# A change to a kernel

A Trainium2 kernel in raw Bass. Each change is traced through the code before it is run; then its result is given, and at the end why.

## The inputs

From the reference program:

~~~python
kernel_name = 'mk_flamingo_gated_d2_seqx_r8_3fdc34'
~~~

The reference program's inputs, by name, type and shape:

~~~text
x: float32 [4, 256, 256]
itok_BxS_13_99985: int32 [4, 256]
ctx_2048: float32 [4, 256, 256]
mask_BxSxS2_ff0: float32 [4, 256, 256]
g_xattn: float32 [2]
g_ffn: float32 [2]
L0_ffn_w_gate: float32 [1024, 256]
L0_ffn_w_up: float32 [1024, 256]
L0_ffn_w_down: float32 [256, 1024]
L1_xattn_wq: float32 [256, 256]
L1_xattn_bq: float32 [256]
L1_xattn_wk: float32 [256, 256]
L1_xattn_bk: float32 [256]
L1_xattn_wv: float32 [256, 256]
L1_xattn_bv: float32 [256]
L1_xattn_wo: float32 [256, 256]
L1_xattn_bo: float32 [256]
L1_ffn_positions: int32 [2, 128]
L1_ffn_ln1_w: float32 [256]
L1_ffn_ln2_w: float32 [256]
L1_ffn_q_w: float32 [3072, 256]
L1_ffn_kv_w: float32 [4160, 256]
L1_ffn_o_w: float32 [256, 2048]
L1_ffn_gate_w: float32 [16, 256]
L1_ffn_w1: float32 [16, 352, 256]
L1_ffn_w2: float32 [16, 256, 176]
L1_ffn_sh_gu_w: float32 [704, 256]
L1_ffn_sh_down_w: float32 [256, 352]
~~~

## The kernel

This version passes the check below. Parts that the changes do not touch are left out, as marked.

~~~python
import concourse.bass as bass
from concourse import mybir
from contextlib import ExitStack
P = 128
B, S, D = 4, 256, 256
T = B * S // P
TB = S // P
C = D // P
E0 = 4
VOCAB = 12500
F0 = 1024
FC = F0 // P
XH, XD = 16, 16
XG = 4
XA = XG * XD + XG
NH, HD, QHD = 16, 128, 192
# ... lines 17 to 19 left out
CH = -(-(E1 * I1 + SHI) // P)
LAST = E1 * I1 + SHI - (CH - 1) * P
# ... lines 22 to 24 left out
SCALE = float(QHD) ** -0.5
XSCALE, WSCALE, QSCALE, HSCALE = 2.0 ** 6, 2.0 ** 8, 2.0 ** 6, 2.0 ** 2
# ... lines 27 to 34 stand in the diff
    with ctx:
        def sb(name, shape, dt=f32):
            return ctx.enter_context(nc.sbuf_tensor(name, shape, dt))
        def sem(name):
            return ctx.enter_context(nc.semaphore(name))
        xs = sb("xs", [P, T, D])
        ctxT_sb = sb("ctxT_sb", [P, C, B * S])
        hid = sb("hid", [P, T, D])
        armK = sb("armK", [P, 16384])
# ... lines 44 to 51 stand in the diff
        thB = temps[:, 1024:2048].rearrange("p (j n) -> p j n", j=2)
        pB = temps[:, 2048:3072]
        qB = temps[:, 3072:3584].bitcast(bf16)
        qTB = temps[:, 3584:4096].bitcast(bf16).rearrange("p (c n) -> p c n", c=FC)
# ... lines 56 to 63 stand in the diff
        scores = armR[:, 0:8192].rearrange("p (r h s) -> p r h s", r=2, h=XH)
        vaug = armR[:, 8192:8192 + T * XH * XA].rearrange("p (t h a) -> p t h a", t=T, h=XH)
        probT = armR[:, 16896:20992].rearrange("p (h l n) -> p h l n", h=XH, l=TB)
        wraw = armR[:, 0:6144].rearrange("p (k n) -> p k n", k=3)
        xw = armR[:, 18944:20992].rearrange("p (k c n) -> p k c n", k=4, c=C)
# ... lines 69 to 72 left out
        SB = (4, 7)
# ... lines 74 to 103 left out
        qk = armW[:, 0:1024].bitcast(fp16).rearrange("p (r k n) -> p r k n", r=2, k=2)
        probD = armW[:, 1024:1792].rearrange("p (r n) -> p r n", r=2)
        probDT = armW[:, 1792:2560].rearrange("p (r n) -> p r n", r=2)
        thE = armW[:, 0:1024].rearrange("p (r n) -> p r n", r=2)
# ... lines 108 to 117 stand in the diff
        qb = sb("qb", [P, 2, D], bf16)
        qTb = sb("qTb", [P, 2, C, P], bf16)
        bqb, bvb, bob = sb("bqb", [P, D]), sb("bvb", [P, D]), sb("bob", [P, D])
        swb = sb("swb", [P, 4, P])
        xwb, xwT = (xw8[:, C * D * k:C * D * k + C * D].bitcast(bf16).rearrange("p (k c n) -> p k c n", k=2, c=C)
                    for k in range(2))
        gw = sb("gw", [P, C, E1])
        tok_i = sb("tok_i", [P, T], mybir.dt.int32)
        tok = sb("tok", [P, T])
        ge = sb("ge", [P, 3, T])
# ... lines 128 to 134 stand in the diff
                JOB[key] = len(JOB)
        ask(("A", 0), ("A", 1))
# ... lines 137 to 154 left out
        wsum, wsc, thr = sb("wsum", [P, 3]), sb("wsc", [P, 3]), sb("thr", [P, 6])
# ... lines 156 to 159 left out
        rdC = sb("rdC", [P, XH])
        mxD, nmD, rsD, riD = (sb(n, [P, 2, 2]) for n in ("mxD", "nmD", "rsD", "riD"))
        lg = sb("lg", [P, 2, 8, E1])
        lw = sb("lw", [P, 2, 3 * E1], bf16)
        wqo = hid[:, 0:4, :].rearrange("p (k c) n -> p k c n", k=2)
        diag = hid[:, 4:6, :].rearrange("p a (i n) -> p (a i) n", i=2)
# ... lines 166 to 180 stand in the diff
            sem("a_" + n) for n in "h hTp hTs z zsel th gu guTp guTs y x1".split())
        b_xq, b_xqTp, b_xqTs, b_gu, b_th, b_p, b_q, b_qTp, b_qTs, b_d, b_x2 = (
            sem("b_" + n) for n in "xq xqTp xqTs gu th p q qTp qTs d x2".split())
        (c_xq, c_xqTp, c_xqTs, c_qp, c_q, c_qTp, c_qTs, c_s, c_sm, c_nm, c_p, c_pTp, c_pTs, c_pv, c_pvs, c_oT, c_o,
         c_oqTp, c_oqTs, c_op, c_x3) = (
            sem("c_" + n) for n in "xq xqTp xqTs qp q qTp qTs s sm nm p pTp pTs pv pvs oT o oqTp oqTs op x3".split())
        (d_h, d_xn, d_vo, d_vofree, d_qkp, d_qs, d_s, d_sm, d_nm, d_e, d_p, d_pTp, d_pTs, d_a, d_as) = (
            sem("d_" + n) for n in "h xn vo vofree qkp qs s sm nm e p pTp pTs a as".split())
        (e_x2, e_x2Tp, e_x2Ts, e_lg, e_lgs, e_ex, e_w, e_wTp, e_wTs, e_gu, e_wb, e_th, e_gud, e_act, e_dn, e_acc, e_yT,
         e_yt, e_out, e_prod, e_hi) = (
            sem("e_" + n) for n in "x2 x2Tp x2Ts lg lgs ex w wTp wTs gu wb th gud act dn acc yT yt out prod hi".split())
        w_hi, w_lo, d_xT2, d_qh, d_ah, trib_ready, d_op, d_added = (sem(n) for n in "w_hi w_lo d_xT2 d_qh d_ah trib_ready d_op d_added".split())
# ... lines 193 to 226 left out
        def misc_plan():
            uses = [("Th", 0)]
            for i in range(FRONT):
                for kind, t in (("TxB", i - 1), ("TqB", i - 2), ("Tg", i), ("To", i - 5), ("Dn", i - 2), ("Toq", i - 5),
                                ("Th", i + 1), ("op", i - 5), ("TxC", i - 2), ("qp", i - 2), ("TqC", i - 2)):
                    if 0 <= t < T:
                        uses.append((kind, t))
            for n, use in enumerate(uses):
                MISC[use] = n
# ... lines 236 to 241 stand in the diff
        @block.sync
# ... lines 243 to 250 stand in the diff
            sp.dma_start(tri[:, :], tri_d).then_inc(ld["tri"], 16)
            for i in range(2):
                sp.dma_start(maskt[:, i, :], mask[i]).then_inc(ld_mask[i], 16)
# ... lines 254 to 260 stand in the diff
            sp.wait_ge(c_pv, XG * T)
            sp.dma_start(armR[:, 16896:20992], vwT).then_inc(ld["vw"], 16)
            sp.wait_ge(c_x3, T)
            sp.dma_start(armK[:, 9216:12288], owT[:, 0:3 * PIECE]).then_inc(ld["ow"], 16)
            sp.dma_start(sel, sel_d).then_inc(ld["sel"], 16)
            for k, (lo, hi) in enumerate(LOADS):
                if k == 1:
                    sp.wait_ge(w_lo, SPLIT["v", PIECES - 1] + 1)
                    sp.dma_start(raw_piece("o", PIECES - 1), owT[:, 3 * PIECE:4 * PIECE]).then_inc(ld["ow_last"], 16)
                    sp.wait_ge(w_lo, SPLIT["o", PIECES - 1] + 1)
                    sp.wait_ge(d_vo, VO["V", B - 1, NV - 1] + 1)
                if k == 2:
                    sp.wait_ge(d_a, B * NH)
                sp.dma_start(armR[:, place[lo]:place[lo] + WCH * (hi - lo)],
                             w_moe[:, WCH * lo:WCH * hi]).then_inc(ld_moe[k], 16)
            for t in range(T):
                sp.wait_ge(e_out, t + 1)
                sp.dma_start(out[:, t, :], xs[:, t, :]).then_inc(st_out, 16)
            sp.wait_ge(st_out, 16 * T)
        @block.gpsimd
        def _(pool):
# ... lines 282 to 289 stand in the diff
                if k == 1:
                    nc.gpsimd.memset(vaug[:, :, :, :], 0.0).then_inc(vaug_zero, 1)
                    pool.wait_ge(vaug_zero, 1)
# ... lines 293 to 308 stand in the diff
            def run(ins):
                steps[0] += 1
# ... lines 311 to 313 left out
            def step(ins):
                run(ins)
                settle()
            V = nc.vector
            def ln_stats(job, src, eps):
                job = JOB[job]
                step(V.bn_stats(st[:, :], src))
                step(V.bn_aggr(mv[:, job, :], st[:, :]))
                V.tensor_scalar(powin[:, job:job + 1], mv[:, job, 1:2], eps, None, ALU.add).then_inc(pow_in, 1)
            def ln_norm(job, src, dst):
# ... lines 324 to 331 stand in the diff
            dve.wait_ge(ld["tok"], 16)
            step(V.tensor_copy(tok[:, :], tok_i[:, :]))
            for e in range(1, E0):
                run(V.tensor_scalar(ge[:, e - 1, :], tok[:, :], float(e * (VOCAB // E0)), None, ALU.is_ge))
            settle()
            run(V.tensor_scalar(em[:, 0, :], ge[:, 0, :], -1.0, 1.0, ALU.mult, ALU.add))
            run(V.tensor_tensor(em[:, 1, :], ge[:, 0, :], ge[:, 1, :], ALU.subtract))
            run(V.tensor_tensor(em[:, 2, :], ge[:, 1, :], ge[:, 2, :], ALU.subtract))
            run(V.tensor_copy(em[:, 3, :], ge[:, 2, :]))
            settle()
# ... lines 342 to 355 stand in the diff
                dve.wait_ge(ld["wqo"], 32)
                rows4 = [wqo[:, k, c, :] for k in range(2) for c in range(C)]
                for i, w in enumerate(rows4):
# ... lines 359 to 362 left out
                for i, w in enumerate(rows4):
                    V.tensor_scalar(diag[:, i, :], ident[:, :], xwc[:, i, 1:2], None, ALU.mult).then_inc(diag_ready, 1)
                    run(V.tensor_scalar(w, w, xwc[:, i, 2:3], MAGIC, ALU.mult, ALU.add))
                settle()
                for i, w in enumerate(rows4):
# ... lines 368 to 374 stand in the diff
            def ternary(k):
                dst = (gub[:, 0, :, :], gub[:, 1, :, :], dnb[:, :, :])[k].rearrange("p c n -> p (c n)")
                step(V.tensor_scalar(dst, wraw[:, k, :], thr[:, 3 + k:4 + k], None, ALU.is_lt))
                V.scalar_tensor_tensor(dst, wraw[:, k, :], thr[:, k:k + 1], dst, ALU.is_gt,
# ... lines 379 to 386 stand in the diff
                    dve.wait_ge(a_hTp, t)
                ln_norm(("A", t), xs[:, t, :], hbuf[:, 0, :]).then_inc(a_h, 1)
# ... lines 389 to 401 left out
            def x1(t):
# ... lines 403 to 431 left out
            def b_quant(t):
# ... lines 433 to 443 left out
                V.tensor_scalar(qB, pB, MAGIC, None, ALU.subtract).then_inc(b_q, 1)
            def b_back(t):
                dve.wait_ge(b_d, t + 1)
                V.scalar_tensor_tensor(xs[:, t, :], bank[misc_bank("Dn", t)][:, 0:D], cb[:, t, 0:1], xs[:, t, :],
                                       ALU.mult, ALU.add).then_inc(b_x2, 1)
            def c_front(t):
# ... lines 450 to 452 left out
                if t >= 1:
                    dve.wait_ge(c_qTp, t)
# ... lines 455 to 459 left out
            def c_query(t):
                dve.wait_ge(c_qp, t + 1)
                dve.wait_ge(c_xq, t + 1)
# ... lines 463 to 469 stand in the diff
                    if t >= 2:
                        dve.wait_ge(c_pTp, T * (t - 1))
                dve.wait_ge(c_s, T * t + k + 1)
# ... lines 473 to 478 left out
                if k % 2 == 1:
                    dve.wait_ge(c_sm, XH * t + 2 * k + 2)
                    V.tensor_scalar(nmC[:, t % 2, 2 * k - 2:2 * k + 2], mxC[:, t % 2, 2 * k - 2:2 * k + 2], -1.0,
                                    None, ALU.mult).then_inc(c_nm, 1)
            def c_out(t):
# ... lines 484 to 492 left out
                quant_round(obuf, cc[:, t, 4:8], oq[:, :]).then_inc(c_o, 1)
            def c_back(t):
# ... lines 495 to 498 left out
                V.scalar_tensor_tensor(xs[:, t, :], obuf, tg[:, 1:2], xs[:, t, :], ALU.mult,
                                       ALU.add).then_inc(c_x3, 1)
            def d_stats(t):
                ln_stats(("D", t), xs[:, t, :], 1e-5)
            def d_square(t):
# ... lines 504 to 513 left out
                V.tensor_scalar(powin[:, j:j + 1], mv[:, j, 1:2], 1e-6, None, ALU.add).then_inc(pow_in, 1)
            def d_scale(t):
                j = JOB["R", t]
                dve.wait_ge(pow_out, j + 1)
                V.tensor_scalar(hbuf[:, t % TB, :], hid[:, t, :], rstd[:, j:j + 1], None, ALU.mult).then_inc(d_xn, 1)
            def vo_read(key):
# ... lines 520 to 525 left out
                if kind in "TX":
                    if n == 0:
                        dve.wait_ge(ld["ln"], 32)
# ... lines 529 to 533 left out
                    full, hi, lo = (a[:, :, P * t:P * t + P] for a in (ctxT_sb, xT2[:, 0], xT2[:, 1]))
                    step(V.tensor_scalar(hi, full, XSCALE, None, ALU.mult))
                    V.scalar_tensor_tensor(lo, full, XSCALE, hi, ALU.mult, ALU.subtract).then_inc(d_xT2, 1)
# ... lines 537 to 540 left out
                elif kind == "G":
                    L = lg[:, u, :, :]
                    step(V.tensor_reduce(L[:, 0, 8:9], bank[p][:, 0:E1], AX.X, ALU.max, negate=True))
                    V.tensor_scalar(L[:, 1, :], bank[p][:, 0:E1], L[:, 0, 8:9], None, ALU.add).then_inc(d_vofree, 1)
                else:
                    dve.wait_ge(e_w, t + 1)
                    dve.wait_ge(ld["sel"], 16)
                    dve.wait_ge(d_vo, n + 1)
                    V.tensor_copy(wTb[:, P * t:P * t + P], halfs(p)[0:3 * E1, 0:P]).then_inc(d_vofree, 1)
            def split_lo(kind, n):
                w = split_piece(kind, n)
                dve.wait_ge(w_hi, SPLIT[kind, n] + 1)
                V.scalar_tensor_tensor(w[:, 1, :], raw_piece(kind, n), WSCALE, w[:, 0, :], ALU.mult,
                                       ALU.subtract).then_inc(w_lo, 1)
            int8_weights()
            for i in range(FRONT):
                a, g, m, s, o = (0 <= i - n < T for n in (0, 1, 2, 3, 5))
                if a:
# ... lines 559 to 574 stand in the diff
                    for u in range(TB):
# ... lines 576 to 583 stand in the diff
                if i + 1 < T:
                    a_norm(i + 1)
# ... lines 586 to 588 left out
                    ternary(1)
                if a:
# ... lines 591 to 614 stand in the diff
                    b_quant(i - 1)
                if i == 1:
                    ternary(2)
# ... lines 618 to 623 stand in the diff
                    ln_stats(("A", i + 2), xs[:, i + 2, :], 1e-5)
                if i == FRONT - 3:
                    for stage in (d_stats, d_square, d_scale):
                        for u in range(TB):
                            stage(u)
# ... lines 629 to 643 left out
            def d_qk_lo(g):
                dve.wait_ge(d_qh, g + 1)
                V.scalar_tensor_tensor(qk[:, g % 2, 1, :], bank[g % 2][:, :], QSCALE / (XSCALE * WSCALE),
                                       qk[:, g % 2, 0, :], ALU.mult, ALU.subtract).then_inc(d_qs, 1)
            def d_attn_lo(g):
                dve.wait_ge(d_ah, g + 1)
                V.scalar_tensor_tensor(attnT[:, g % 2, 1, :], bank[5][:, 0:S], QSCALE, attnT[:, g % 2, 0, :],
                                       ALU.mult, ALU.subtract).then_inc(d_as, 1)
# ... lines 652 to 658 left out
            def e_square(t):
# ... lines 660 to 664 left out
                V.tensor_scalar(powin[:, j:j + 1], mv[:, j, 1:2], 1e-6, None, ALU.add).then_inc(pow_in, 1)
# ... lines 666 to 696 left out
            dve.wait_ge(ld["tri"], 16)
            V.tensor_copy(trib[:, :], tri[:, :]).then_inc(trib_ready, 1)
            G = B * NH
            for i in range(STEPS):
# ... lines 701 to 720 left out
                for u in range(TB):
                    before, after = TB * (b - 1) + u, TB * (b + 1) + u
# ... lines 723 to 730 left out
            for n in range(2 * CH):
                half, c = divmod(n, CH)
                r, rows = n % 2, P if c < CH - 1 else LAST
# ... lines 734 to 736 left out
                if c < ROUTED:
                    V.tensor_tensor(g, g, bank[2 * r + 1][0:rows, :], ALU.mult).then_inc(e_gud, 1)
                    dve.wait_ge(e_gud, n + 1)
                    dve.wait_ge(e_wb, half * ROUTED + c + 1)
# ... lines 741 to 755 left out
                V.tensor_tensor(actE[0:rows, r, 1, :], g, actE[0:rows, r, 0, :], ALU.subtract).then_inc(e_act, 1)
            for t in range(T):
                dve.wait_ge(e_yt, t + 1)
                step(V.scalar_tensor_tensor(hid[:, t, :], bank[t % 2][:, 0:D], YSCALE, hid[:, t, :], ALU.mult, ALU.add))
                V.scalar_tensor_tensor(xs[:, t, :], hid[:, t, :], tg[:, 3:4], xs[:, t, :], ALU.mult,
                                       ALU.add).then_inc(e_out, 1)
# ... lines 762 to 771 stand in the diff
            act.wait_ge(ld["gates"], 16)
            A.activation(tg[:, :], gcol[:, :], ACT.Tanh).then_inc(tg_ready, 1)
            def copy(dst, src, s):
                A.copy(dst, src).then_inc(s, 1)
# ... lines 776 to 780 left out
            def a_tanh(t):
# ... lines 782 to 784 left out
                A.activation(ubuf, zbuf, ACT.Tanh, scale=0.5).then_inc(a_th, 1)
# ... lines 786 to 795 left out
            def b_tanh(t, j):
# ... lines 797 to 801 left out
                A.activation(thB[:, j, :], bank[0][:, :], ACT.Tanh, scale=cb[:, t, 3:4]).then_inc(b_th, 1)
# ... lines 803 to 807 left out
            def c_xT(t):
# ... lines 809 to 811 left out
                copy(qTb[:, 1, :, :], halfs(misc_bank("TxC", t))[:, 0:D], c_xqTs)
            def c_qT(t):
# ... lines 814 to 820 stand in the diff
                    sc = scores[:, t % 2, h, :]
                    ins = A.activation(sc, sc, ACT.Exp, bias=nmC[:, t % 2, h:h + 1])
                ins.then_inc(c_p, 1)
            def c_pT(t, n):
                act.wait_ge(c_pTp, T * t + n + 1)
                if t >= 1:
                    act.wait_ge(c_pv, XG * (t - 1) + n // 2 + 1)
                copy(probT[:, 2 * n:2 * n + 2, :, :], bank[5][:, :], c_pTs)
            def c_oT_(t):
                act.wait_ge(c_pv, XG * (t + 1))
                if t >= 1:
                    act.wait_ge(c_oT, t)
                copy(oT_sb[:, :, :], bank[6][0:XA, :], c_pvs)
            def c_oqT(t):
                act.wait_ge(c_oqTp, t + 1)
# ... lines 836 to 848 stand in the diff
                    if k:
                        act.wait_ge(wabs_ready, k)
                    A.activation(armR[:, 6144:8192], wraw[:, k, :], ACT.Abs,
                                 accum_out=wsum[:, k:k + 1]).then_inc(wabs_ready, 1)
            def split_hi(kind, n):
                for k, (lo, hi) in enumerate(LOADS):
                    if (kind, n) == ("moe", lo):
                        act.wait_ge(ld_moe[k], 16)
                if kind in "kqv" and n == 0:
                    act.wait_ge(ld[kind + "w"], 16)
# ... lines 859 to 865 stand in the diff
                    act.wait_ge(d_vo, VO["V", B - 1, TB - 1] + 1)
                if SPLIT[kind, n]:
                    act.wait_ge(w_lo, SPLIT[kind, n])
# ... lines 869 to 875 stand in the diff
                    b_xT(i - 1)
                if a:
                    a_tanh(i)
                if i == 0:
                    magnitudes()
                if r:
# ... lines 882 to 893 stand in the diff
                    c_exp(i - 3, 0)
                if o:
                    c_oqT(i - 5)
                if r:
# ... lines 898 to 903 stand in the diff
                if m:
                    c_xT(i - 2)
# ... lines 906 to 929 left out
            def route_exp(b):
                for u in range(TB):
                    act.wait_ge(d_vofree, VO["G", b, u] + 1)
                    A.activation(lg[:, u, 1, :], lg[:, u, 1, :], ACT.Exp).then_inc(e_ex, 1)
            G = B * NH
            act.wait_ge(ternary_ready, 3)
            for i in range(STEPS):
                b, h = divmod(i, NH)
                if 4 <= i < G + 4:
# ... lines 939 to 942 left out
                    A.activation(attnT[:, g % 2, 0, :], bank[5][:, 0:S], ACT.Copy, scale=QSCALE).then_inc(d_ah, 1)
# ... lines 944 to 972 left out
            for n in range(2 * CH):
                half, c = divmod(n, CH)
                r, rows = n % 2, P if c < CH - 1 else LAST
# ... lines 976 to 984 left out
                if c < ROUTED:
                    act.wait_ge(e_prod, half * ROUTED + c + 1)
# ... lines 987 to 990 left out
                copy(actE[0:rows, r, 0, :], thE[0:rows, r, :], e_hi)
                if c == CH - 1:
                    act.wait_ge(e_dn, n + 1)
                    for k in range(C):
                        copy(ctxT_sb[:, k, 512 * half:512 * half + 512], bank[6 + k][:, :], e_yT)
        @block.tensor
# ... lines 997 to 1021 stand in the diff
                if n >= 2:
                    before, tile = MISC_USES[n - 2]
                    pe.wait_ge(READER[before], tile + 1)
                return misc_bank(kind, t)
            def transposes(p, src, n, identity, done):
                for c in range(n):
                    last = Tr(p[:, P * c:P * c + P], src[:, P * c:P * c + P], identity)
                last.then_inc(done, 1)
# ... lines 1030 to 1091 left out
            def c_project(t):
# ... lines 1093 to 1095 left out
                pe.wait_ge(swb_ready, 3)
                for i in range(C):
                    last = M(bank[p][:, 0:D], qTb[:, 1, i, :], xwT[:, 0, i, :], start=i == 0, stop=i == C - 1)
                last.then_inc(c_qp, 1)
# ... lines 1100 to 1116 stand in the diff
                if m >= 1:
                    pe.wait_ge(c_pTs, m)
                for i in range(4):
                    h, l = 2 * n + i // 2, i % 2
                    last = Tr(bank[5][:, P * i:P * i + P], scores[:, t % 2, h, P * l:P * l + P], ident[:, :])
                last.then_inc(c_pTp, 1)
            def c_pv_(t, g):
                pe.wait_ge(c_pTs, T * t + 2 * g + 2)
                if t == 0 and g == 0:
                    pe.wait_ge(v_ready, XG * T)
# ... lines 1127 to 1150 left out
            def vo_make(key):
# ... lines 1152 to 1164 left out
                elif kind == "G":
                    pe.wait_ge(d_vofree, VO["X", b, u] + 1)
                    pe.wait_ge(ld["gw"], 16)
# ... lines 1168 to 1183 left out
            def d_qk(g):
# ... lines 1185 to 1193 left out
                for k, kind in enumerate("qk"):
                    for i in range(C):
                        for m, (w_, x_) in enumerate(PARTS):
                            last = M(bank[g % 2][:, S * k:S * k + S],
                                     split_piece(kind, q)[:, w_, 512 * i + HD * at:512 * i + HD * at + HD],
# ... lines 1199 to 1205 stand in the diff
                a, g, m, s, r, o = (0 <= i - n < T for n in range(6))
# ... lines 1207 to 1222 stand in the diff
                    b_tq(i - 2)
                unit(0)
# ... lines 1225 to 1232 left out
                if m:
                    b_down(i - 2)
# ... lines 1235 to 1241 stand in the diff
                            for n in range(C):
                                at = 512 * k + D * n + P * c
# ... lines 1244 to 1261 left out
                unit(4)
                if i == 1:
# ... lines 1264 to 1270 stand in the diff
                unit(5)
# ... lines 1272 to 1279 left out
            def d_score(g):
# ... lines 1281 to 1292 left out
                M(s[:, 2 * P:3 * P], identb[:, :], trib[:, :], start=False, stop=True).then_inc(d_s, 1)
# ... lines 1294 to 1309 left out
            def d_project(g):
# ... lines 1311 to 1315 left out
                if g == 0:
                    pe.wait_ge(c_sm, XH * T)
# ... lines 1318 to 1343 left out
            def e_down(n):
                half, c = divmod(n, CH)
                r, rows = n % 2, P if c < CH - 1 else LAST
                pe.wait_ge(e_act, n + 1)
                if n == 0:
                    pe.wait_ge(d_added, B)
# ... lines 1350 to 1357 left out
            for n in range(2 * CH):
                half, c = divmod(n, CH)
                r, rows = n % 2, P if c < CH - 1 else LAST
# ... lines 1361 to 1364 left out
                if n == 0:
                    pe.wait_ge(ld["sel"], 16)
# ... lines 1367 to 1398 left out
def kernel(**inputs):
# ... lines 1400 to 1403 left out
    def tiles(a):
        a = a.reshape(-1, P, a.shape[-1])
        return np.ascontiguousarray(a.transpose(1, 0, 2))
    def rows(v):
        return np.ascontiguousarray(np.broadcast_to(v.reshape(1, -1), (P, v.size)))
    def flat(a):
        return np.ascontiguousarray(a.reshape(P, -1))
    def pieces(w):
# ... lines 1412 to 1418 stand in the diff
    w1, w2 = g["L1_ffn_w1"], g["L1_ffn_w2"]
    sgu, sdn = g["L1_ffn_sh_gu_w"], g["L1_ffn_sh_down_w"]
    pad = np.zeros((CH * P - E1 * I1 - SHI, D), np.float32)
    up = np.concatenate([w1[:, I1:, :].reshape(-1, D), sgu[SHI:], pad])
    gate = np.concatenate([w1[:, :I1, :].reshape(-1, D), sgu[:SHI], pad])
    down = np.concatenate([w2.transpose(0, 2, 1).reshape(-1, D), sdn.T, pad])
# ... lines 1425 to 1428 left out
    qw = g["L1_ffn_q_w"].reshape(NH, QHD, D)[:, :HD, :].reshape(NH * HD, D)
    kv = g["L1_ffn_kv_w"]
    arrays = {
        "x": tiles(g["x"].reshape(-1, D)),
        "itok": np.ascontiguousarray(g["itok_BxS_13_99985"].reshape(T, P).T),
        "ctxT": tiles(g["ctx_2048"].reshape(-1, D).T),
        "mask": np.ascontiguousarray(g["mask_BxSxS2_ff0"].reshape(T, P, S)),
        "gates": rows(np.concatenate([g["g_xattn"], g["g_ffn"]])),
        "w_gate": flat(tiles(g["L0_ffn_w_gate"].T)),
# ... lines 1438 to 1448 stand in the diff
        "ln2c": np.ascontiguousarray(g["L1_ffn_ln2_w"].reshape(C, P).T),
        "qwT": pieces(qw),
        "kwT": pieces(kv[:NH * HD]),
        "vwT": pieces(kv[NH * HD:2 * NH * HD]),
# ... lines 1453 to 1459 stand in the diff
    for n, a in arrays.items():
        aps[n] = nc.dram_tensor("in_" + n, a.shape, mybir.dt.from_np(a.dtype), kind="ExternalInput").ap()
    aps["sel_d"] = aps["sel_d"].bitcast(mybir.dt.bfloat16)
    out = nc.dram_tensor("out_y", (P, T, D), mybir.dt.float32, kind="ExternalOutput").ap()
    flamingo(nc, out=out, **aps)
# ... lines 1465 to 1467 left out
~~~

## The check

Each version is built for the chip and then run in the instruction-level simulator with its race detector on. The run must end, and the outputs must be finite and agree with the reference within bounds. A version can fail by a data race, a semaphore race, a deadlock, NaN or inf, wrong values, a read of memory that it has not written, or a refusal by the build. The simulator fills memory that was never written with NaN and refuses most reads of bytes that still belong to an earlier tile.

## Change 1, to the kernel above

~~~diff
--- before.py
+++ after.py
@@ -27,8 +27,8 @@
 ASCALE = HSCALE / (WSCALE * XSCALE) ** 2
 YSCALE = 0.5 / (HSCALE * WSCALE)
 AHEAD = 4
-def flamingo(nc, x, itok, ctxT, mask, gates, w_gate, w_up, w_down, wq, wkT, wvT, wo, bq, bkc, bv, bo,
-             ln1c, ln2c, qwT, kwT, vwT, owT, gate_wT, w_moe, ident_d, tri_d, headmask_d, sel_d, out):
+def flamingo(nc, x, itok, ctxT, mask, gates, w_gate, w_up, w_down, wq, wkT, wvT, wo, bq, bk, bv, bo,
+             ln1c, ln2c, qwT, kwT, vwT, owT, gate_wT, w_moe, ident_d, tri_d, sel_d, out):
     f32, bf16, fp16 = mybir.dt.float32, mybir.dt.bfloat16, mybir.dt.float16
     ALU, ACT, AX = mybir.AluOpType, mybir.ActivationFunctionType, mybir.AxisListType
     ctx = ExitStack()
@@ -44,8 +44,10 @@
         armR = sb("armR", [P, 20992])
         armW = sb("armW", [P, 3072])
         xw8 = sb("xw8", [P, 4 * C * D // 2])
-        keysm = armK[:, 0:8192].rearrange("p (b c h s) -> p b c h s", b=2, c=C, h=8)
-        kraw = armK[:, 8192:10240].rearrange("p (c n) -> p c n", c=C)
+        keysT = armK[:, 4096:8192].bitcast(fp16).rearrange("p (b k n) -> p b k n", b=B, k=XH // 2)
+        bkb = armK[:, 8192:8448]
+        stage = armK[:, 9216:10240].bitcast(fp16).rearrange("p (w n) -> p w n", w=2)
+        kstage, qstage = stage[:, 0, :], stage[:, 1, :]
         temps = armK[:, 10240:16384]
         zbuf, ubuf, gubuf = (temps[:, 256 * i:256 * i + 256] for i in range(3))
         obuf = temps[:, 768:1024]
@@ -56,8 +58,8 @@
         oT_sb = temps[0:XA, 4096:4608].rearrange("p (g n) -> p g n", g=XG)
         oq = temps[:, 4608:4736].bitcast(bf16)
         oqT = temps[:, 4736:4864].bitcast(bf16).rearrange("p (c n) -> p c n", c=C)
-        qTC = temps[:, 4864:5376].rearrange("p (r c n) -> p r c n", r=2, c=C)
-        guT = temps[:, 5376:5632].rearrange("p (c n) -> p c n", c=C)
+        qTC = temps[:, 4864:5888].bitcast(fp16).rearrange("p (r k n) -> p r k n", r=2, k=XH // 2)
+        guT = temps[:, 5888:6144].rearrange("p (c n) -> p c n", c=C)
         sel = armK[0:3 * E1, 14336:14336 + ROUTED * P // 2].bitcast(bf16)
         wTb = armK[0:3 * E1, 15744:15744 + T * P // 2].bitcast(bf16)
         xT2 = armK[:, 12288:14336].bitcast(fp16).rearrange("p (k c n) -> p k c n", k=2, c=C)
@@ -108,10 +110,10 @@
         actE = armW[:, 1024:2048].bitcast(fp16).rearrange("p (r k n) -> p r k n", r=2, k=2)
         ident = sb("ident", [P, P])
         identb = sb("identb", [P, P], bf16)
+        identh = sb("identh", [P, P], fp16)
         ones = sb("ones", [P, P])
         tri = sb("tri", [P, P])
         trib = sb("trib", [P, P], bf16)
-        headmask = sb("headmask", [P, 8])
         maskt = sb("maskt", [P, 2, S])
         hbuf = sb("hbuf", [P, 3, D])
         hT = sb("hT", [P, C, P])
@@ -128,7 +130,7 @@
         em = sb("em", [P, E0, T])
         ey = sb("ey", [P, E0, T])
         gcol, tg = sb("gcol", [P, 4]), sb("tg", [P, 4])
-        bk_sb, ln1_sb, ln2_sb = sb("bk_sb", [P, C]), sb("ln1_sb", [P, C]), sb("ln2_sb", [P, C])
+        ln1_sb, ln2_sb = sb("ln1_sb", [P, C]), sb("ln2_sb", [P, C])
         JOB = {}
         def ask(*keys):
             for key in keys:
@@ -166,15 +168,15 @@
         bank = [ctx.enter_context(nc.psum_tensor(f"bank{i}", [P, 512], f32)) for i in range(8)]
         def halfs(i):
             return bank[i][:, :].bitcast(bf16)
-        names = ("x0 x1 tok gates ctx wkv consts raw biases wqo cols tri ln gw sel qw kw vw ow ow_last").split()
+        names = ("x0 x1 tok gates ctx wkv consts raw biases wqo tri ln gw sel qw kw vw ow ow_last").split()
         ld = {n: sem("ld_" + n) for n in names}
         ld_mask = [sem(f"ld_mask{i}") for i in range(2)]
         ld_moe = [sem(f"ld_moe{i}") for i in range(len(LOADS))]
         st_out = sem("st_out")
         vec_step, pow_in, pow_out = sem("vec_step"), sem("pow_in"), sem("pow_out")
-        (identb_ready, tg_ready, ones_ready, vaug_zero, kproj, kraw_ready, keysm_ready, vproj, v_ready, wabs_ready,
+        (identb_ready, tg_ready, ones_ready, vaug_zero, kproj, keys_staged, keys_T, keysT_ready, stage_zero, vproj, v_ready, wabs_ready,
          wsum_ready, ternary_ready, xwb_ready, xwT_psum, xwT_ready, diag_ready, swb_psum, swb_ready) = (
-            sem(n) for n in ("identb_ready tg_ready ones_ready vaug_zero kproj kraw_ready keysm_ready vproj v_ready "
+            sem(n) for n in ("identb_ready tg_ready ones_ready vaug_zero kproj keys_staged keys_T keysT_ready stage_zero vproj v_ready "
                              "wabs_ready wsum_ready ternary_ready xwb_ready xwT_psum xwT_ready diag_ready swb_psum "
                              "swb_ready").split())
         a_h, a_hTp, a_hTs, a_z, a_zsel, a_th, a_gu, a_guTp, a_guTs, a_y, a_x1 = (
@@ -236,6 +238,10 @@
             return uses
         FRONT = T + 5
         MISC_USES = misc_plan()
+        KV = {}
+        for i, tiles in ((1, range(0, 3)), (2, range(3, 6)), (3, range(6, 8))):
+            for k, item in enumerate([("K", t) for t in tiles] + [("V", t) for t in tiles]):
+                KV[i, k] = item
         def misc_bank(kind, t):
             return 2 + MISC[kind, t] % 2
         block = ctx.enter_context(nc.Block())
@@ -243,8 +249,8 @@
         def _(sp):
             sp.dma_start(xs[:, 0:2, :], x[:, 0:2, :]).then_inc(ld["x0"], 16)
             sp.dma_start(ctxT_sb[:, :, :], ctxT).then_inc(ld["ctx"], 16)
-            sp.dma_start(xw[:, 0:2, :, :], wkT).then_inc(ld["wkv"], 16)
-            sp.dma_start(xw[:, 2, :, :], wvT).then_inc(ld["wkv"], 16)
+            sp.dma_start(xw[:, 0, :, :], wkT).then_inc(ld["wkv"], 16)
+            sp.dma_start(xw[:, 1, :, :], wvT).then_inc(ld["wkv"], 16)
             for k, w in enumerate((w_gate, w_up, w_down)):
                 sp.dma_start(wraw[:, k, :], w).then_inc(ld["raw"], 16)
             sp.dma_start(xs[:, 2:T, :], x[:, 2:T, :]).then_inc(ld["x1"], 16)
@@ -254,7 +260,6 @@
             for t in range(2, T):
                 sp.wait_ge(c_sm, XH * (t - 1))
                 sp.dma_start(maskt[:, t % 2, :], mask[t]).then_inc(ld_mask[t % 2], 16)
-            sp.wait_ge(c_s, T * (T - TB))
             sp.dma_start(armK[:, 0:4096], kwT).then_inc(ld["kw"], 16)
             sp.wait_ge(c_s, T * T)
             sp.dma_start(armK[:, 4096:8192], qwT).then_inc(ld["qw"], 16)
@@ -282,8 +287,7 @@
             nc.gpsimd.memset(nhalf[:, :], -0.5).then_inc(ones_ready, 1)
             nc.gpsimd.memset(ones[:, :], 1.0).then_inc(ones_ready, 1)
             pool.wait_ge(ones_ready, 2)
-            keys_at = {2: (0, 0), 3: (0, 1), 4: (1, 0), 5: (1, 1), JOB["C", 3]: (2, 0), JOB["B", 5]: (2, 1),
-                       JOB["C", 5]: (3, 0), JOB["B", 7]: (3, 1)}
+            nc.gpsimd.memset(armK[:, 9216:10240], 0.0).then_inc(stage_zero, 1)
             for k in range(JOBS):
                 pool.wait_ge(pow_in, k + 1)
                 nc.gpsimd.tensor_tensor(rstd[:, k:k + 1], powin[:, k:k + 1], nhalf[:, :], ALU.pow).then_inc(pow_out, 1)
@@ -293,16 +297,6 @@
                     for j in range(XG):
                         v = vaug.rearrange("p t (g j) a -> p t g j a", j=XG)[:, :, :, j, XG * XD + j:XG * XD + j + 1]
                         nc.gpsimd.memset(v, 1.0).then_inc(vaug_zero, 1)
-                if k in keys_at:
-                    b, c = keys_at[k]
-                    pool.wait_ge(kraw_ready, 2 * C)
-                    if k == 2:
-                        pool.wait_ge(ld["consts"], 32)
-                    if b >= 2:
-                        pool.wait_ge(c_s, T * TB * (b - 1))
-                    nc.gpsimd.tensor_tensor(
-                        keysm[:, b % 2, c, :, :], kraw[:, c, None, S * b:S * b + S].broadcast_to([P, 8, S]),
-                        headmask[:, :, None].broadcast_to([P, 8, S]), ALU.mult).then_inc(keysm_ready, 1)
         @block.vector
         def _(dve):
             steps = [0]
@@ -324,8 +318,9 @@
                 job = JOB[job]
                 dve.wait_ge(pow_out, job + 1)
                 return V.tensor_scalar(dst, src, mv[:, job, 0:1], rstd[:, job:job + 1], ALU.subtract, ALU.mult)
-            dve.wait_ge(ld["consts"], 32)
+            dve.wait_ge(ld["consts"], 16)
             V.tensor_copy(identb[:, :], ident[:, :]).then_inc(identb_ready, 1)
+            V.tensor_copy(identh[:, :], ident[:, :]).then_inc(identb_ready, 1)
             dve.wait_ge(ld["x0"], 16)
             ln_stats(("A", 0), xs[:, 0, :], 1e-5)
             ln_stats(("A", 1), xs[:, 1, :], 1e-5)
@@ -342,14 +337,28 @@
             dve.wait_ge(tg_ready, 1)
             step(V.tensor_scalar(ey[:, :, :], em[:, :, :], tg[:, 0:1], 0.5, ALU.mult, ALU.mult))
             ln_norm(("A", 0), xs[:, 0, :], hbuf[:, 0, :]).then_inc(a_h, 1)
+            def stacked(rows, stage, hi, lo):
+                rows = rows.rearrange("p (h d) -> p h d", d=XD)
+                s = stage.rearrange("p (h k d) -> p h k d", h=XH, d=XD)
+                step(V.tensor_copy(s[:, :, hi, :], rows[:, :, None, :].broadcast_to([P, XH, 2, XD])))
+                return V.tensor_tensor(s[:, :, lo, :], rows, s[:, :, 0, :], ALU.subtract)
+            def keys(t):
+                if t == 0:
+                    dve.wait_ge(ld["biases"], 64)
+                    dve.wait_ge(stage_zero, 1)
+                dve.wait_ge(kproj, t + 1)
+                step(V.tensor_tensor(obuf, bank[6][:, 0:D], bkb, ALU.add))
+                if t:
+                    dve.wait_ge(keys_T, t)
+                stacked(obuf, kstage, slice(0, 3, 2), 1).then_inc(keys_staged, 1)
             def values(t):
                 if t == 0:
                     dve.wait_ge(vaug_zero, 1 + XG)
-                    dve.wait_ge(ld["biases"], 48)
+                    dve.wait_ge(ld["biases"], 64)
                 dve.wait_ge(vproj, t + 1)
                 for j in range(XG):
                     o = vaug[:, t, :, :].rearrange("p (g j) a -> p g j a", j=XG)[:, :, j, XD * j:XD * j + XD]
-                    i0 = bank[6 + t % 2][:, 0:D].rearrange("p (g j d) -> p g j d", j=XG, d=XD)[:, :, j, :]
+                    i0 = bank[6][:, 0:D].rearrange("p (g j d) -> p g j d", j=XG, d=XD)[:, :, j, :]
                     i1 = bvb[:, :].rearrange("p (g j d) -> p g j d", j=XG, d=XD)[:, :, j, :]
                     V.tensor_tensor(o, i0, i1, ALU.add).then_inc(v_ready, 1)
             def int8_weights():
@@ -368,7 +377,7 @@
                     V.tensor_scalar(xwb[:, i // C, i % C, :], w, MAGIC, None, ALU.subtract).then_inc(xwb_ready, 1)
             def ternary_scales():
                 dve.wait_ge(wsum_ready, 1)
-                step(V.tensor_scalar(wsc[:, :], bank[5][:, 0:3], 1.0 / (F0 * D), 1e-5, ALU.mult, ALU.add))
+                step(V.tensor_scalar(wsc[:, :], bank[7][:, 0:3], 1.0 / (F0 * D), 1e-5, ALU.mult, ALU.add))
                 run(V.tensor_scalar(thr[:, 0:3], wsc[:, :], 0.5, None, ALU.mult))
                 run(V.tensor_scalar(thr[:, 3:6], wsc[:, :], -0.5, None, ALU.mult))
                 settle()
@@ -379,8 +388,8 @@
                                        ALU.subtract).then_inc(ternary_ready, 1)
             def int8_scales():
                 dve.wait_ge(swb_psum, 1)
-                V.tensor_scalar(swb[:, 0:2, :], bank[5][:, 0:256], 0.25, None, ALU.mult).then_inc(swb_ready, 1)
-                V.tensor_copy(swb[:, 2:4, :], bank[5][:, 256:512]).then_inc(swb_ready, 1)
+                V.tensor_scalar(swb[:, 0:2, :], bank[7][:, 0:256], 0.25, None, ALU.mult).then_inc(swb_ready, 1)
+                V.tensor_copy(swb[:, 2:4, :], bank[7][:, 256:512]).then_inc(swb_ready, 1)
                 V.tensor_scalar(bqb[:, :], bqb[:, :], 0.25, None, ALU.mult).then_inc(swb_ready, 1)
             def a_norm(t):
                 if t >= 1:
@@ -463,7 +472,10 @@
                 h = hbuf[:, 2, :]
                 step(V.scalar_tensor_tensor(h, bank[misc_bank("qp", t)][:, 0:D], cc[:, t, 1:2],
                                             swb[:, 0:2, :].rearrange("p a n -> p (a n)"), ALU.mult, ALU.mult))
-                V.tensor_tensor(h, h, bqb[:, :], ALU.add).then_inc(c_q, 1)
+                step(V.tensor_tensor(h, h, bqb[:, :], ALU.add))
+                if t >= 1:
+                    dve.wait_ge(c_qTp, t)
+                stacked(h, qstage, slice(0, 2), 2).then_inc(c_q, 1)
             def c_scores(t, k):
                 if k == 0:
                     dve.wait_ge(ld_mask[t % 2], 16 * (t // 2 + 1))
@@ -559,16 +571,16 @@
                     zsel(i)
                 if s:
                     c_scores(i - 3, 0)
-                if i in (1, 2):
-                    values(T // 2 * (i - 1) + 0)
+                if (i, 0) in KV:
+                    (keys if KV[i, 0][0] == "K" else values)(KV[i, 0][1])
                 if a:
                     a_gated(i)
                 if g:
                     b_hidden(i - 1, 0)
                 if s:
                     c_scores(i - 3, 1)
-                if i in (1, 2):
-                    values(T // 2 * (i - 1) + 1)
+                if (i, 1) in KV:
+                    (keys if KV[i, 1][0] == "K" else values)(KV[i, 1][1])
                 if o:
                     c_out(i - 5)
                 if i == FRONT - 1:
@@ -576,8 +588,8 @@
                         vo_read(("T", 0, u))
                 if s:
                     c_scores(i - 3, 2)
-                if i in (1, 2):
-                    values(T // 2 * (i - 1) + 2)
+                if (i, 2) in KV:
+                    (keys if KV[i, 2][0] == "K" else values)(KV[i, 2][1])
                 if m:
                     b_back(i - 2)
                     c_front(i - 2)
@@ -591,24 +603,30 @@
                     x1(i)
                 if s:
                     c_scores(i - 3, 3)
-                if i in (1, 2):
-                    values(T // 2 * (i - 1) + 3)
+                if (i, 3) in KV:
+                    (keys if KV[i, 3][0] == "K" else values)(KV[i, 3][1])
                 if o:
                     c_back(i - 5)
                 if g:
                     b_hidden(i - 1, 1)
                 if s:
                     c_scores(i - 3, 4)
+                if (i, 4) in KV:
+                    (keys if KV[i, 4][0] == "K" else values)(KV[i, 4][1])
                 if i in (FRONT - 4, FRONT - 3):
                     split_lo("k", 2 * (i - FRONT + 4))
                 if m:
                     c_query(i - 2)
                 if s:
                     c_scores(i - 3, 5)
+                if (i, 5) in KV:
+                    (keys if KV[i, 5][0] == "K" else values)(KV[i, 5][1])
                 if a:
                     b_front(i)
                 if s:
                     c_scores(i - 3, 6)
+                if (i, 6) in KV:
+                    (keys if KV[i, 6][0] == "K" else values)(KV[i, 6][1])
                 if i == 0:
                     dve.wait_ge(ld["x1"], 16)
                 if g:
@@ -618,6 +636,8 @@
                     int8_scales()
                 if s:
                     c_scores(i - 3, 7)
+                if (i, 7) in KV:
+                    (keys if KV[i, 7][0] == "K" else values)(KV[i, 7][1])
                 if i in (FRONT - 4, FRONT - 3):
                     split_lo("k", 2 * (i - FRONT + 4) + 1)
                 if i + 2 < T:
@@ -762,10 +782,10 @@
         @block.scalar
         def _(act):
             A = nc.scalar
-            for dst, src, n in ((ident[:, :], ident_d, "consts"), (headmask[:, :], headmask_d, "consts"),
-                                (gcol[:, :], gates, "gates"), (bk_sb[:, :], bkc, "cols"), (tok_i[:, :], itok, "tok"),
+            for dst, src, n in ((ident[:, :], ident_d, "consts"),
+                                (gcol[:, :], gates, "gates"), (tok_i[:, :], itok, "tok"),
                                 (hid[:, 0:2, :], wq, "wqo"), (hid[:, 2:4, :], wo, "wqo"),
-                                (gw[:, :, :], gate_wT, "gw"), (bvb[:, :], bv, "biases"), (bqb[:, :], bq, "biases"),
+                                (gw[:, :, :], gate_wT, "gw"), (bvb[:, :], bv, "biases"), (bqb[:, :], bq, "biases"), (bkb, bk, "biases"),
                                 (bob[:, :], bo, "biases"), (ln1_sb[:, :], ln1c, "ln"), (ln2_sb[:, :], ln2c, "ln"),
                                 ):
                 act.dma_start(dst, src).then_inc(ld[n], 16)
@@ -814,7 +834,7 @@
                 act.wait_ge(c_qTp, t + 1)
                 if t >= 2:
                     act.wait_ge(c_s, T * (t - 1))
-                copy(qTC[:, t % 2, :, :], bank[misc_bank("TqC", t)][:, 0:D], c_qTs)
+                copy(qTC[:, t % 2, :, :], bank[misc_bank("TqC", t)][:, :].bitcast(fp16), c_qTs)
             def c_exp(t, g):
                 act.wait_ge(c_nm, XG * t + g + 1)
                 for h in range(XG * g, XG * g + XG):
@@ -836,13 +856,10 @@
                 if t >= 1:
                     act.wait_ge(c_op, t)
                 copy(oqT[:, :, :], halfs(misc_bank("Toq", t))[:, 0:D], c_oqTs)
-            def keys():
-                act.wait_ge(ld["cols"], 16)
-                for k in range(2 * C):
-                    c, half = divmod(k, 2)
-                    act.wait_ge(kproj, k + 1)
-                    A.activation(kraw[:, c, 512 * half:512 * half + 512], bank[6 + k % 2][:, :], ACT.Identity,
-                                 bias=bk_sb[:, c:c + 1]).then_inc(kraw_ready, 1)
+            def keys(t):
+                act.wait_ge(keys_T, t + 1)
+                b, l = divmod(t, TB)
+                copy(keysT[:, b, :, P * l:P * l + P], bank[5][:, :].bitcast(fp16), keysT_ready)
             def magnitudes():
                 act.wait_ge(ld["raw"], 48)
                 for k in range(3):
@@ -859,7 +876,7 @@
                 if kind == "o":
                     act.wait_ge(ld["ow_last" if n == PIECES - 1 else "ow"], 16)
                 if (kind, n) == ("k", 0):
-                    act.wait_ge(keysm_ready, C * B)
+                    act.wait_ge(keys_staged, T)
                 if (kind, n) == ("v", 0):
                     act.wait_ge(c_op, T)
                 if (kind, n) == ("moe", 0):
@@ -869,7 +886,6 @@
                 A.activation(split_piece(kind, n)[:, 0, :], raw_piece(kind, n), ACT.Copy,
                              scale=WSCALE).then_inc(w_hi, 1)
             a_hT(0)
-            keys()
             for i in range(FRONT):
                 a, g, m, s, r, o = (0 <= i - n < T for n in range(6))
                 if g:
@@ -882,12 +898,16 @@
                     c_pT(i - 4, 0)
                 if g:
                     b_tanh(i - 1, 0)
+                if KV.get((i, 0), "V")[0] == "K":
+                    keys(KV[i, 0][1])
                 if m:
                     b_qT(i - 2)
                 if r:
                     c_pT(i - 4, 1)
                 if a:
                     a_guT(i)
+                if KV.get((i, 1), "V")[0] == "K":
+                    keys(KV[i, 1][1])
                 if r:
                     c_pT(i - 4, 2)
                 if s:
@@ -898,6 +918,8 @@
                     c_pT(i - 4, 3)
                 if i + 1 < T:
                     a_hT(i + 1)
+                if KV.get((i, 2), "V")[0] == "K":
+                    keys(KV[i, 2][1])
                 if i == 1:
                     act.wait_ge(xwT_psum, 1)
                     copy(xwT.rearrange("p k c n -> p (k c n)"), halfs(4)[:, 0:1024], xwT_ready)
@@ -997,25 +1019,26 @@
         def _(pe):
             M = nc.tensor.matmul
             Tr = nc.tensor.transpose
-            def keys():
-                pe.wait_ge(ld["wkv"], 32)
-                for k in range(2 * C):
-                    c, half = divmod(k, 2)
-                    if k >= 2:
-                        pe.wait_ge(kraw_ready, k - 1)
-                    for i in range(C):
-                        last = M(bank[6 + k % 2][:, :], xw[:, 0, i, P * c:P * c + P],
-                                 ctxT_sb[:, i, 512 * half:512 * half + 512], start=i == 0, stop=i == C - 1)
-                    last.then_inc(kproj, 1)
-            def values(t):
-                if t < 2:
-                    pe.wait_ge(kraw_ready, 3 + t)
+            def key_value(item):
+                n = list(KV.values()).index(item)
+                if n == 0:
+                    pe.wait_ge(ld["wkv"], 32)
                 else:
-                    pe.wait_ge(v_ready, XG * (t - 1))
+                    before, tile = list(KV.values())[n - 1]
+                    if before == "K":
+                        pe.wait_ge(keys_staged, tile + 1)
+                    else:
+                        pe.wait_ge(v_ready, XG * (tile + 1))
+                kind, t = item
                 for i in range(C):
-                    last = M(bank[6 + t % 2][:, 0:D], ctxT_sb[:, i, P * t:P * t + P], xw[:, 2, i, :],
+                    last = M(bank[6][:, 0:D], ctxT_sb[:, i, P * t:P * t + P], xw[:, 0 if kind == "K" else 1, i, :],
                              start=i == 0, stop=i == C - 1)
-                last.then_inc(vproj, 1)
+                last.then_inc(kproj if kind == "K" else vproj, 1)
+            def keys_transposed(t):
+                pe.wait_ge(keys_staged, t + 1)
+                if t:
+                    pe.wait_ge(keysT_ready, t)
+                transposes(bank[5][:, :].bitcast(fp16), kstage, XH // 2, identh[:, :], keys_T)
             PARTS = ((0, 0), (0, 1), (1, 0))
             def misc(kind, t):
                 n = MISC[kind, t]
@@ -1100,17 +1123,19 @@
             def c_tq(t):
                 p = misc("TqC", t)
                 pe.wait_ge(c_q, t + 1)
-                transposes(bank[p], hbuf[:, 2, :], C, ident[:, :], c_qTp)
+                transposes(bank[p][:, :].bitcast(fp16), qstage, XH // 2, identh[:, :], c_qTp)
             def c_score(t, k):
-                c, pair = divmod(k, 4)
                 n = T * t + k
                 if k == 0:
                     pe.wait_ge(c_qTs, t + 1)
-                    pe.wait_ge(keysm_ready, C * (t // TB + 1))
+                    pe.wait_ge(keysT_ready, TB * (t // TB + 1))
                 if n >= 2:
                     pe.wait_ge(c_sm, 2 * (n - 1))
-                M(bank[SB[k % 2]][:, :], qTC[:, t % 2, c, :], keysm[:, t // TB % 2, c, 2 * pair:2 * pair + 2, :],
-                  start=True, stop=True).then_inc(c_s, 1)
+                for j in range(2):
+                    rows = slice(64 * j, 64 * j + 64)
+                    last = M(bank[SB[k % 2]][:, S * j:S * j + S], qTC[rows, t % 2, k, :], keysT[rows, t // TB, k, :],
+                             start=True, stop=True)
+                last.then_inc(c_s, 1)
             def c_tp(t, n):
                 m = T * t + n
                 pe.wait_ge(c_p, XG * t + n // 2 + 1)
@@ -1199,7 +1224,7 @@
                                      xT2[:, x_, i, S * b:S * b + S], start=i == 0 and m == 0,
                                      stop=i == C - 1 and m == 2)
                 last.then_inc(d_qkp, 1)
-            pe.wait_ge(identb_ready, 1)
+            pe.wait_ge(identb_ready, 2)
             a_th_(0)
             pe.wait_ge(ld["ctx"], 16)
             for i in range(FRONT):
@@ -1207,16 +1232,16 @@
                 def unit(k):
                     if s:
                         c_score(i - 3, k)
-                    if i in (1, 2) and k < T // 2:
-                        values(T // 2 * (i - 1) + k)
+                    if KV.get((i, k - 1), "V")[0] == "K":
+                        keys_transposed(KV[i, k - 1][1])
+                    if (i, k) in KV:
+                        key_value(KV[i, k])
                     if r:
                         if k in (2, 4, 6):
                             c_pv_(i - 4, k // 2 - 1)
                         c_tp(i - 4, k)
                 if a:
                     a_zz(i)
-                if i == 0:
-                    keys()
                 if g:
                     b_tx(i - 1)
                 if m:
@@ -1235,7 +1260,7 @@
                 if i == 0:
                     pe.wait_ge(wabs_ready, 3)
                     pe.wait_ge(ones_ready, 2)
-                    M(bank[5][:, 0:3], ones[:, :], wsum[:, :], start=True, stop=True).then_inc(wsum_ready, 1)
+                    M(bank[7][:, 0:3], ones[:, :], wsum[:, :], start=True, stop=True).then_inc(wsum_ready, 1)
                     pe.wait_ge(xwb_ready, 4)
                     for k in range(2):
                         for c in range(C):
@@ -1264,7 +1289,7 @@
                     pe.wait_ge(diag_ready, 4)
                     pe.wait_ge(ternary_ready, 1)
                     for n in range(4):
-                        last = M(bank[5][:, P * n:P * n + P], ones[:, :], diag[:, n, :], start=True, stop=True)
+                        last = M(bank[7][:, P * n:P * n + P], ones[:, :], diag[:, n, :], start=True, stop=True)
                     last.then_inc(swb_psum, 1)
                 if m:
                     c_project(i - 2)
@@ -1412,7 +1437,6 @@
         return flat(w.reshape(4, -1, C, P).transpose(3, 0, 2, 1))
     eye = np.eye(P, dtype=np.float32)
     tri = np.where(np.tril(np.ones((P, P), bool)), 0.0, -1e9 / SCALE * QSCALE ** 2).astype(np.float32)
-    heads = (np.arange(P)[:, None] // XD == np.arange(8)[None, :]).astype(np.float32)
     expert = np.arange(ROUTED * P) // I1
     sel = np.where(expert[None, :] == (np.arange(3 * E1) % E1)[:, None],
                    np.float32(ASCALE).view(np.uint32) >> 16, 0).astype(np.uint16)
@@ -1438,11 +1462,11 @@
         "w_up": flat(tiles(g["L0_ffn_w_up"].T)),
         "w_down": flat(tiles(g["L0_ffn_w_down"].T)),
         "wq": tiles(g["L1_xattn_wq"]),
-        "wkT": np.ascontiguousarray(np.stack([tiles(g["L1_xattn_wk"].T)] * 2, axis=1)),
+        "wkT": tiles(g["L1_xattn_wk"].T),
         "wvT": tiles(g["L1_xattn_wv"].T),
         "wo": tiles(g["L1_xattn_wo"]),
         "bq": rows(g["L1_xattn_bq"]),
-        "bkc": np.ascontiguousarray(g["L1_xattn_bk"].reshape(C, P).T),
+        "bk": rows(g["L1_xattn_bk"]),
         "bv": rows(g["L1_xattn_bv"]),
         "bo": rows(g["L1_xattn_bo"]),
         "ln1c": np.ascontiguousarray(g["L1_ffn_ln1_w"].reshape(C, P).T),
@@ -1453,7 +1477,7 @@
         "owT": flat(tiles(g["L1_ffn_o_w"].T)),
         "gate_wT": tiles(g["L1_ffn_gate_w"].T),
         "w_moe": moe.reshape(P, -1),
-        "ident_d": eye, "tri_d": tri, "headmask_d": heads, "sel_d": sel,
+        "ident_d": eye, "tri_d": tri, "sel_d": sel,
     }
     nc = bacc.Bacc("TRN2", target_bir_lowering=False, num_devices=1)
     aps = {}
~~~

### Trace

**Step 1. The hunks.**
- 27: `bkc` becomes `bk`; `headmask_d` goes.
- 44: `keysm`, `kraw` give way to fp16 `keysT` (armK 4096:8192), `bkb` (8192:8448), fp16 `stage` (9216:10240).
- 56: `qTC` becomes fp16 over temps 4864:5888; `guT` moves to 5888:6144.
- 108, 128: `identh` added; `headmask`, `bk_sb` removed.
- 166: `keys_staged keys_T keysT_ready stage_zero` replace `kraw_ready keysm_ready`; `cols` goes.
- 236: table `KV`.
- 243: wk, wv go to `xw[:, 0]`, `xw[:, 1]`.
- 254: the `c_s` wait before the `kwT` load goes.
- 282, 293: Pool zeroes `stage`; the `keysm` block goes.
- 324: `consts` wait 16; `identh` copy.
- 342: `stacked`, DVE `keys`; `values` reads bank 6; `biases` 64.
- 368, 379, 1235, 1264: `wsum`, `swb` move from bank 5 to bank 7.
- 463: `c_query` writes `qstage`.
- 559 to 618: DVE calls by `KV`.
- 762: ACT loads `bkb`.
- 814, 836, 859, 869 to 898: fp16 `qTC` copy; ACT `keys(t)` from bank 5; `split_hi` waits `keys_staged`.
- 997, 1199, 1207: `key_value`, `keys_transposed`; `identb_ready` 2.
- 1100: `c_tq` on `qstage`; `c_score` becomes two 64-row matmuls.
- 1412 to 1453: host arrays.

**Step 2. Shapes and space.** T = 8, TB = 2, C = 2. `keysT`: 8192 fp16 = 4 × 8 × 256. Each stage is 1024 fp16 = 16 heads × 4 × 16. `qTC`: 2048 fp16 = 2 × 8 × 128. `guT` ends at temps 6144, the end of `temps`. Eight transposes of 128 fp16 fill 1024 fp16, one bank. `identh` adds 256 bytes per partition. The views are disjoint and fit.

**Step 3. Arithmetic.** Key slots per head are [hi, lo, hi, 0], query slots [hi, hi, lo, 0]. The 64-row product is hi·hi + hi·lo + lo·hi. Transpose k holds head 2k on rows 0:64 and head 2k+1 on rows 64:128, and matmul j writes columns 256j, the old head order. Slot 3 is zeroed by the Pool memset. DVE `keys(0)` waits `stage_zero`, and the first `c_query` (i = 2) follows it on DVE. The values are right.

**Step 4. Counts.** `consts` has one load now, 16. `biases` has bv, bq, bk, bo, 64. If unchanged left-out lines still wait `biases` 48, they run after `keys(0)` on DVE unless they run before unit 0 of i = 1; those lines are left out. `identb_ready` reaches 2. `keys_staged`, `keys_T`, `keysT_ready` each reach 8. `v_ready` reaches 32 = XG·T.

**Step 5. Bank 6.** Order: K0 K1 K2 V0 V1 V2 | K3 K4 K5 V3 V4 V5 | K6 K7 V6 V7. Each matmul waits for the reader of the one before: V0 waits `keys_staged` 3, K3 waits `v_ready` 12, V7 waits `v_ready` 28. `c_pv_(0, 0)` waits `v_ready` 32 before its use. `obuf` is used by DVE alone in the printed lines, and `keys` settles it with `step`. Ordered.

**Step 6. Bank 5 and `kstage`.** DVE waits `keys_T` t before rewriting `kstage`. PE waits `keysT_ready` t before overwriting bank 5. Does `c_tp(0, 0)` at i = 4 overwrite bank 5 while ACT copies key 7? It waits `c_p` 1, raised by ACT `c_exp(0, 0)` at i = 3. That call lies between the slot 1 copy (key 7 is `KV[3, 1]`) and slot 2, so it comes after on ACT's FIFO queue. Closed.

**Step 7. Deadlock?** At i = 1: PE unit 0 makes K0; DVE stages it; PE unit 1 transposes, then K1; ACT slot 0 copies; unit 2 waits `keysT_ready` 1. At i = 3, `c_score(0, 0)` needs `keysT_ready` 2, met in i = 1. ACT slot 0 of i = 3 needs `keys_T` 7 from unit 1, and `b_qT` comes after it. Whether PE needs that copy before unit 1 lies in lines 1225 to 1232, left out; `b_down` is printed after them. `c_score(6, 0)` needs 8, met by i = 3. No printed cycle.

**Step 8. The removed SP wait.** Does `kwT` overwrite something live? armK 0:4096 held `keysm` and now holds no printed front-stage view. The load still follows `c_sm` 96. `qwT` overwrites `keysT` after `c_s` 64, the last score. The destination of `split_piece("k")` is left out. `split_hi` waits `keys_staged` 8, which covers the last `bkb` read. `owT` into 9216 waits `c_x3` T, after all stage use.

**Step 9. Bank 7.** `wsum` is read by `ternary_scales`; the `swb` matmuls wait `ternary_ready` 1. `c_score(0, 1)` writes bank 7 after `c_qTs` 1, which descends from `c_project`'s `swb_ready` 3. Ordered.

**Step 10. `qstage`.** `c_query(t)` waits `c_qTp` t before `stacked`. `c_tq` waits `c_q` t + 1. `hbuf[:, 2]` is now DVE-only here. The printed wait in `c_front` on `c_qTp` t remains satisfiable. `qTC` reuse keeps `c_s` T(t − 1). Closed.

**Step 11. The two score matmuls.** For t = 0, k = 0:
- j = 0: operands on partitions 0:64, output `bank[4][:, 0:256]`, partitions 0:128.
- j = 1: operands on partitions 64:128, output `bank[4][:, 256:512]`, partitions 0:128.

The Trainium skill, "TensorE: Matmul & The Clock Gate", states that the row tile follows the operands' start partition and that matmuls in distinct row groups run concurrently, starting a few nanoseconds apart. These are row tiles 0 and 64. Both write one bank, on all four quadrants.

Does anything order them? The loop holds no wait, and only `last.then_inc(c_s, 1)` follows. The waits on `c_qTs`, `keysT_ready` and `c_sm` all stand before the loop. Program order of start and end does not stop the overlap. The Trainium skill, "PSUM — Partial Sum Buffer", states that different row tiles cannot access one bank at once, that software must synchronise them, and that two such writes into one bank and quadrant raise the collision error. Disjoint columns do not help. The old code issued one full-row matmul here. The second `start=True` clears only bits, so the arithmetic alone is sound. This is an unordered bank conflict.

**Step 12. Legality.** fp16 transposes write PSUM with an fp16 identity, unit step, even runs, word-aligned. ACT reads PSUM as fp16, which is allowed. DVE `keys` takes one PSUM input. Start partition 64 is a legal tile row. Pool touches SBUF only. Nothing printed breaks an operand rule.

**Step 13. Weighing.** Counts, buffers and values close. The one fault is the pair in `c_score`: two row tiles write `bank[SB[k % 2]]` with no wait between them, on every schedule, first at `c_score(0, 0)` in i = 3. The forecast is a PSUM bank conflict. A refusal of the pair at build time, or a detector that accepts queue order, are the lesser possibilities.

Verdict before the run: it fails with a data race (chance of passing: 27 in 100).

### Result

The version failed with a data race.

~~~text
PsumBankConflict: PSUM bank conflict (core 0): PE WRITE(bank4) and the earlier PE WRITE(bank4) both use PSUM bank 4, partitions 0-31, and nothing orders them: the earlier instruction is PE instruction #186 and engine PE is only synchronized with PE instructions through #171. PSUM collision: two Tensor Engine matmuls from different row tiles (stationary operands at SBUF partitions 0 and 64, tiling mode 64x128) write the same PSUM bank quadrant (partitions 0-127 and 0-127) without ordering. The PE array runs different row tiles of one tiling mode concurrently; on trn2 this is NRT error 1004 (PSUM_COLLISION) at 4 or more fp32 columns per matmul and silently wrong sums at 1-2 columns.
Prior Instruction I-5984 :  PE Matmult wait:S[keysT_ready]>=2 out=[dt.float32@bank4_set:[[512, 128], [1, 256]]] in=[dt.float16@armK_set+8192:[[32768, 64], [1, 256]], dt.float16@armK_set+30208:[[32768, 64], [1, 128]]] start_tensor_calc=True stop_tensor_calc=True tile_size=(64, 128) tile_position=(0, 0) 
Current Instruction I-5985 :  PE Matmult out=[dt.float32@bank4_set+256:[[512, 128], [1, 256]]] in=[dt.float16@armK_set+2105344:[[32768, 64], [1, 256]], dt.float16@armK_set+2127360:[[32768, 64], [1, 128]]] start_tensor_calc=True stop_tensor_calc=True tile_size=(64, 128) tile_position=(64, 0)  update:S[c_s]++1
~~~

## Trying a fix

Step 11 found this fault. Instructions I-5984 (`tile_position=(0, 0)`) and I-5985 (`(64, 0)`) are j = 0 and j = 1 of `c_score(0, 0)`, both writing bank 4. This repair makes the second matmul wait for the first one's completion, since program order and disjoint columns do not separate row tiles.

~~~diff
--- before.py
+++ after.py
@@ -174,4 +174,5 @@
         ld_moe = [sem(f"ld_moe{i}") for i in range(len(LOADS))]
         st_out = sem("st_out")
+        c_half = sem("c_half")
         vec_step, pow_in, pow_out = sem("vec_step"), sem("pow_in"), sem("pow_out")
         (identb_ready, tg_ready, ones_ready, vaug_zero, kproj, keys_staged, keys_T, keysT_ready, stage_zero, vproj, v_ready, wabs_ready,
@@ -1134,6 +1135,10 @@
                 for j in range(2):
                     rows = slice(64 * j, 64 * j + 64)
+                    if j:
+                        pe.wait_ge(c_half, n + 1)
                     last = M(bank[SB[k % 2]][:, S * j:S * j + S], qTC[rows, t % 2, k, :], keysT[rows, t // TB, k, :],
                              start=True, stop=True)
+                    if j == 0:
+                        last.then_inc(c_half, 1)
                 last.then_inc(c_s, 1)
             def c_tp(t, n):
~~~

The first matmul of score n raises `c_half` to n + 1 and the second waits for that count, so the pair cannot overlap. `c_s` still rises once per score and still implies both halves. Consecutive scores alternate banks, and reuse waits for `c_sm`. The wait needs only an earlier PE instruction, so it adds no cycle. One more semaphore is needed. The remaining risk is a second fault in the new staging or in left-out lines, such as the `split_piece` destination. Chance of passing: 80 in 100.

The patched version passed the check.

The pass confirms that the second matmul's wait on `c_half` orders each pair of halves, and that no second fault in the staging or in left-out lines stopped this run; it was not run on a chip. The patch cures the fault: writes into one bank and quadrant from two row tiles of one tiling mode need this order. It gives up the overlap of the two halves and keeps the change whole. No other printed place shows such a pair.

## Why change 1 failed

The rule is in the message and in the Trainium skill, "PSUM — Partial Sum Buffer": different row tiles may not access one PSUM bank at the same time, and software has to order them, whatever their columns. Before the change, `c_score` issued one matmul over all 128 rows into the bank, so there was no second row tile to order.

A chip would be harmed: at 256 columns per matmul the skill page and the message give error 1004 (not run on a chip).

The trace in hindsight. Step 11 decided it, and the message bears it out. The result settles step 13's doubts: the build accepted the pair, and the detector did not take queue order as ordering. Steps 4 (`biases` waits), 7 (PE lines before unit 1) and 8 (`split_piece` destination) rested on left-out lines. The failing run stopped at the first `c_score`, so the later closures in steps 6, 8 and 10 were first run to the end in the patched version, which passed with those lines unchanged.

To carry over. When a change splits a matmul by slicing its operands' partitions (0:64 and 64:128), list each piece's PSUM bank and quadrants: pieces from different row tiles that share a bank and quadrant need a wait or an explicit drain between them, or separate banks, even with disjoint columns.
